# A change to a kernel

A Trainium2 kernel in raw Bass. Each change is traced through the code before it is run; then its result is given, and at the end why.

## The inputs

From the reference program:

~~~python
kernel_name = 'mk_seq_postln_d1_jaxref_r4_cf2db9'
_drawn_inputs = setup_inputs
def setup_inputs(seed: int=0):
    np.random.seed(seed)
    _w = jnp.asarray
    def _L0_attn_setup():
        import jax, jax.numpy as jnp
        import numpy as np
        B, L, D, H = (4, 256, 256, 16)
        HD = D // H
        MAX_LEN = 256
        SCALE = HD ** 0.5
        def _rel_idx(seq_len):
            r = jnp.arange(seq_len)
            dist = r[None, :] - r[:, None]
            return jnp.clip(dist, -MAX_LEN, MAX_LEN) + MAX_LEN
        key = jax.random.key(seed)
        ks = jax.random.split(key, 7)
        sd = 1.0 / np.sqrt(D)
        x = jax.random.normal(ks[0], (B, L, D), dtype=jnp.float32)
        Wq = jax.random.normal(ks[1], (D, D), dtype=jnp.float32) * sd
        Wk = jax.random.normal(ks[2], (D, D), dtype=jnp.float32) * sd
        Wv = jax.random.normal(ks[3], (D, D), dtype=jnp.float32) * sd
        Wo = jax.random.normal(ks[4], (D, D), dtype=jnp.float32) * sd
        pek = jax.random.normal(ks[5], (2 * MAX_LEN + 1, HD), dtype=jnp.float32) / np.sqrt(HD)
        pev = jax.random.normal(ks[6], (2 * MAX_LEN + 1, HD), dtype=jnp.float32) / np.sqrt(HD)
        return {'x': x, 'Wq': Wq, 'Wk': Wk, 'Wv': Wv, 'Wo': Wo, 'pek': pek, 'pev': pev}
    _L0_attn_in = _L0_attn_setup()
    def _L0_ffn_setup():
        import jax, jax.numpy as jnp
        import numpy as np
        DIM = 256
        HIDDEN = 768
        SCALE = 1.0 / 127.0
        def _dequant(w_int, dtype):
            return w_int.astype(dtype) * jnp.asarray(SCALE, dtype)
        key = jax.random.key(seed)
        k_x, k_g, k_u, k_d = jax.random.split(key, 4)
        x = jax.random.normal(k_x, (4, 512, DIM), dtype=jnp.float32)
        w_gate = jax.random.randint(k_g, (HIDDEN, DIM), -127, 128, dtype=jnp.int32)
        w_up = jax.random.randint(k_u, (HIDDEN, DIM), -127, 128, dtype=jnp.int32)
        w_down = jax.random.randint(k_d, (DIM, HIDDEN), -127, 128, dtype=jnp.int32)
        return {'x': x, 'w_gate': w_gate, 'w_up': w_up, 'w_down': w_down}
    _L0_ffn_in = _L0_ffn_setup()
    _d = {'L0_attn_x': _L0_attn_in['x'], 'L0_attn_Wq': _L0_attn_in['Wq'], 'L0_attn_Wk': _L0_attn_in['Wk'], 'L0_attn_Wv': _L0_attn_in['Wv'], 'L0_attn_Wo': _L0_attn_in['Wo'], 'L0_attn_pek': _L0_attn_in['pek'], 'L0_attn_pev': _L0_attn_in['pev'], 'L0_ffn_w_gate': _L0_ffn_in['w_gate'], 'L0_ffn_w_up': _L0_ffn_in['w_up'], 'L0_ffn_w_down': _L0_ffn_in['w_down']}
    _x0 = _d['L0_attn_x']
    _d['L0_attn_x'] = jax.random.normal(jax.random.fold_in(jax.random.key(seed), 1), (16, 1024, 256), dtype=_x0.dtype)
    del _x0
    return _d
def setup_inputs(seed=0):
    import zlib
    import numpy as np
    out = dict(_drawn_inputs(seed))
    spreads = {}
    factors = {}
    for name, (base, spread) in spreads.items():
        noise = np.random.default_rng([zlib.crc32(name.encode()), seed]).standard_normal(out[name].shape)
        drawn = base * np.exp(spread * noise) if base else spread * noise
        out[name] = jnp.asarray(drawn.astype(out[name].dtype))
    for name, factor in factors.items():
        out[name] = (out[name] * factor).astype(out[name].dtype)
    return out
~~~

## The kernel

This version passes the check below. Parts that the changes do not touch are left out, as marked.

~~~python
from contextlib import ExitStack
import concourse.bass as bass
from concourse import mybir
ALU = mybir.AluOpType
ACT = mybir.ActivationFunctionType
F32 = mybir.dt.float32
BF16 = mybir.dt.bfloat16
I32 = mybir.dt.int32
AX = mybir.AxisListType
P = 128
HD = 16
MAXD = 256
GRP = 4
# ... lines 14 to 18 left out
ROWS = HD * len(TERMS_Q)
# ... lines 20 to 26 left out
def peeled(eng, n, body):
    body(0, True, n == 1)
    if n > 2:
        with eng.Fori(1, n - 1) as i:
# ... lines 31 to 36 left out
def project(nc, x, wq, wk, wv, pek, pev, qk_scr, v_scr):
# ... lines 38 to 40 left out
    with ExitStack() as ctx:
        sb = lambda n, s, d=F32: ctx.enter_context(nc.sbuf_tensor(n, s, d))
        ps = lambda n, s: ctx.enter_context(nc.psum_tensor(n, s, F32))
        sem = lambda n: ctx.enter_context(nc.semaphore(n))
        ident = sb("p_ident", [P, P])
# ... lines 46 to 55 left out
        tr_ps = ps("p_tr_ps", [P, 2, CHUNK])
        pr_ps = ps("p_pr_ps", [P, 2, CHUNK])
        v_ps = ps("p_v_ps", [P, 2, 2, dim])
        id_zero, id_ready = sem("p_id_zero"), sem("p_id_ready")
        w_loaded, w_tr, w_ready = sem("p_w_loaded"), sem("p_w_tr"), sem("p_w_ready")
        v_pad = sem("p_v_pad")
        x_loaded = [sem(f"p_x_loaded{i}") for i in range(2)]
        xt_mm, xt_ready = sem("p_xt_mm"), sem("p_xt_ready")
        pr_mm, full_ready = sem("p_pr_mm"), sem("p_full_ready")
        hi_ready, rest_ready, mid_ready, lo_ready = sem("p_hi"), sem("p_rest_ready"), sem("p_mid"), sem("p_lo")
        v_mm, v_ready = sem("p_v_mm"), sem("p_v_ready")
        part_saved = [sem(f"p_part_saved{i}") for i in range(4)]
        v_saved = [sem(f"p_v_saved{i}") for i in range(2)]
# ... lines 69 to 72 left out
        def _(sp):
            for i, w in enumerate((wq, wk, wv)):
# ... lines 75 to 109 left out
        def _(pool):
            pool.memset(ident[:, :], 0.0).then_inc(id_zero, 1)
            pool.wait_ge(id_zero, 1)
            pool.affine_select(out=ident[:, :], in_=ident[:, :], compare_op=ALU.not_equal, fill=1.0, base=0,
# ... lines 114 to 124 left out
        def _(pe):
            pe.wait_ge(id_ready, 1)
            pe.wait_ge(w_loaded, 16 * 6)
            for i in range(3):
                for c in range(2):
# ... lines 130 to 132 left out
                    for t in range(2):
                        mm = pe.transpose(tr_ps[:, n % 2, t * P:(t + 1) * P], w_in[:, i, t, c * P:(c + 1) * P], ident[:, :])
                    mm.then_inc(w_tr, 1)
            pe.wait_ge(w_ready, 6)
            def transposes(r, j):
                pe.wait_ge(x_loaded[j], 16 * (r + 1))
                for c in range(2):
                    for t in range(CT):
                        mm = pe.transpose(tr_ps[:, c, t * P:(t + 1) * P], x_in[:, j, t, c * P:(c + 1) * P], ident[:, :])
                    mm.then_inc(xt_mm, 1)
            transposes(0, 0)
            def body(r, first, last):
                for j in range(2):
                    pe.wait_ge(xt_ready, 2 * (2 * r + j) + 2)
                    for m in range(4):
# ... lines 148 to 150 left out
                        for c in range(2):
                            mm = pe.matmul(pr_ps[:, m % 2], w_t[:, m // 2, c, (m % 2) * P:(m % 2 + 1) * P],
                                           x_t[:, j, c], start=(c == 0), stop=(c == 1))
                        mm.then_inc(pr_mm, 1)
                    if j == 0 or not last:
                        transposes(r + j, 1 - j)
                    for h in range(2):
                        if j or not first:
                            pe.wait_ge(v_ready, 2 * (2 * r + j) + h - 1)
                        for t in range(2):
                            for c in range(2):
                                mm = pe.matmul(v_ps[:, h, t], x_t[:, j, c, (2 * h + t) * P:(2 * h + t + 1) * P],
                                               w_t[:, 2, c], start=(t == 0 and c == 0), stop=(c == 1),
                                               skip_group_check=True)
                        mm.then_inc(v_mm, 1)
            peeled(pe, n_iter, body)
        @block.scalar
        def _(act):
            for n in range(6):
# ... lines 170 to 174 left out
                act.activation(dst, src, ACT.Copy).then_inc(w_ready, 1)
            def take_x(r, j):
                for c in range(2):
                    act.wait_ge(xt_mm, 2 * (2 * r + j) + c + 1)
                    act.activation(x_t[:, j, c], tr_ps[:, c], ACT.Copy).then_inc(xt_ready, 1)
            take_x(0, 0)
            def body(r, first, last):
                for j in range(2):
                    def middle(m):
# ... lines 184 to 186 left out
                        act.activation(part(m, 1), rest[:, m % 2], ACT.Copy).then_inc(mid_ready, 1)
                    for m in range(4):
# ... lines 189 to 192 left out
                        if m < 2:
                            act.activation(full[:, m % 2], pr_ps[:, m % 2], ACT.Copy, scale=float(HD) ** -0.5) \
                                .then_inc(full_ready, 1)
                        else:
                            act.activation(full[:, m % 2], pr_ps[:, m % 2], ACT.Identity, bias=pe0[:, 0:1]) \
# ... lines 198 to 207 left out
        def _(dve):
# ... lines 209 to 222 left out
                            .then_inc(rest_ready, 1)
                    for h in range(2):
                        dve.wait_ge(v_mm, 2 * (2 * r + j) + h + 1)
                        if j or not first:
                            dve.wait_ge(v_saved[h], 16 * 4 * (2 * r + j))
                        dve.tensor_tensor(
                            v_out[:, h, :, :, 0:HD].rearrange("p t h c -> p (t h) c"),
                            v_ps[:, h].rearrange("p t (h c) -> p (t h) c", c=HD),
                            pv0[:, :].unsqueeze(1).to_broadcast([P, 2 * dim // HD, HD]), ALU.add).then_inc(v_ready, 1)
            peeled(dve, n_iter, body)
def attention(nc, qk_scr, v_scr, pek, pev, attn):
    n_iter, groups, width, seq = attn.shape
    QB = seq // P
# ... lines 236 to 243 stand in the diff
    BIAS_W = B_OWN + GRP * MAXD
    X_OLD, X_RAW, X_OWN, X_STEP = 0, WIDE, ROW + WIDE + BAND, WIDE + P
    PROB_W = X_OWN + GRP * MAXD
    with ExitStack() as ctx:
        sb = lambda n, s, d=F32: ctx.enter_context(nc.sbuf_tensor(n, s, d))
        ps = lambda n, s: ctx.enter_context(nc.psum_tensor(n, s, F32))
        sem = lambda n: ctx.enter_context(nc.semaphore(n))
        sem2 = lambda n: [sem(f"{n}{i}") for i in range(2)]
        bias_scr = nc.dram_tensor("bias_scr", (4, P + P * WIDE), F32).ap()
        prob_scr = nc.dram_tensor("prob_scr", (4, P * WIDE), F32).ap()
        ident = sb("a_ident", [P, P])
        pk_in = sb("a_pk_in", [HD, MAXD + 1])
        pk_diff = sb("a_pk_diff", [HD, MAXD])
# ... lines 257 to 261 left out
        pv = sb("a_pv", [P, 2, VW])
        q_s = sb("a_q", [P, 2, GRP, seq], BF16)
        k_s = sb("a_k", [P, 2, GRP, seq], BF16)
        v_s = sb("a_v", [P, 2, QB, GRP, VW])
        b_out = sb("a_b_out", [P, 2, GRP, MAXD])
        bias = sb("a_bias", [P, 2, BIAS_W])
        neg_s = sb("a_neg_s", [P, 2, BAND])
        far_neg = sb("a_far_neg", [P, GRP])
        neg_max = sb("a_neg_max", [P, GRP])
        far = [sb(f"a_far{i}", [P, GRP, n * P]) for i, n in enumerate((QB - 3, 1))]
        prob = sb("a_prob", [P, 4, PROB_W])
        wide0 = sb("a_wide0", [P, P + GRP * P])
        older = sb("a_older", [P, GRP + 1, P])
        none = sb("a_none", [P, GRP + 1, P])
        p_t = [sb(f"a_p_t{i}", [P, GRP, n * P]) for i, n in enumerate((QB, QB // 2))]
        band = sb("a_band", [P, 2, GRP, MAXD])
        band_t = sb("a_band_t", [P, 2, GRP, MAXD])
# ... lines 279 to 285 stand in the diff
        pool_turn, dve_turn = sem("a_pool_turn"), sem("a_dve_turn")
        qk_loaded, v_loaded = sem2("a_qk_loaded"), sem2("a_v_loaded")
        b_mm, b_evac = sem("a_b_mm"), sem("a_b_evac")
        b_saved, b_loaded = sem2("a_b_saved"), sem2("a_b_loaded")
        qk_mm, far_max, max_ready, exp_ready = sem("a_qk_mm"), sem("a_far_max"), sem("a_max_ready"), sem("a_exp_ready")
        old_masked, own_masked = sem("a_old_masked"), sem("a_own_masked")
        older_ready, wide_ready = sem("a_older_ready"), sem("a_wide_ready")
        p_saved, p_loaded = [sem(f"a_p_saved{i}") for i in range(4)], sem2("a_p_loaded")
        t_mm, r_mm = sem("a_t_mm"), sem("a_r_mm")
# ... lines 295 to 306 stand in the diff
            return ORDER[k % QB]
        def near(qb):
            return min(qb + 1, 3)
        def spread(first, step, n):
            return bass.AP(first.tensor, first.offset, [first.ap[0], [step, n], first.ap[-1]])
        def slots(tile, at, n):
            return spread(tile[:, at:at + P], MAXD, n)
        def near_bias(par, h, n):
            at = B_OLD + h * MAXD + (3 - n) * B_STEP
            return spread(bias[:, par, at:at + P], B_STEP, n)
        def near_prob(k, h, n):
            if q_block(k) == 0:
                return wide0[:, (h + 1) * P:(h + 2) * P].unsqueeze(1)
            at = X_OLD + h * MAXD + (3 - n) * X_STEP
            return spread(prob[:, k % 4, at:at + P], X_STEP, n)
        def prob_block(k, h, b):
            qb = q_block(k)
            if qb == 0:
                return wide0[:, (h + 1) * P:(h + 2) * P]
            if b <= qb - 3:
                return far[k % 2][:, h, b * P:(b + 1) * P]
            at = X_OLD + h * MAXD + (b - qb + 2) * X_STEP
            return prob[:, k % 4, at:at + P]
        def wide_prob(k):
            return prob[:, k % 4, X_RAW:X_RAW + WIDE] if q_block(k) else wide0[:, :]
        def run_of(qb):
            return ROW if qb else GRP * P
        def moved_bias(k):
            return b_out[:, k % 2].rearrange("p h j -> p (h j)")[:, 0:run_of(q_block(k))]
        def moved_band(k):
            return band[:, k % 2].rearrange("p h j -> p (h j)")[:, 0:run_of(q_block(k))]
        def band_block(k, h, n):
            if q_block(k) == 0:
                return moved_band(k)[:, h * P:(h + 1) * P]
            return band[:, k % 2, h, n * P:(n + 1) * P]
        def first_j(qb):
            return P if qb == 0 else 0
        def upto(per_tile, r, k):
            whole = sum(per_tile(q_block(t)) for t in range(TILES))
            return r * whole + (k // TILES) * whole + sum(per_tile(q_block(t)) for t in range(k % TILES))
        def t_banks(qb):
            return [range(b, min(b + 4, qb + 1)) for b in range(0, qb + 1, 4)]
        def t_engine(qb, u, i):
            return ("dve", "act")[i if qb >= 4 else u % 2]
        def band_engine(i):
            return ("dve", "act")[i]
        def t_done(eng, r, k, u, i):
            banks = lambda qb: [(h, b) for h in range(GRP) for b in range(len(t_banks(qb))) if t_engine(qb, h, b) == eng]
            of_tile = banks(q_block(k))
            return upto(lambda qb: len(banks(qb)), r, k) + (len(of_tile) if i < 0 else of_tile.index((u, i)) + 1)
        def t_made(r, k, u):
            return upto(lambda qb: GRP * len(t_banks(qb)), r, k) + (u + 1) * len(t_banks(q_block(k)))
        def pair(r, k):
            return 16 * (QB * r + k // 2 + 1)
        def quad(r, k):
            return 16 * (QB // 2 * r + k // 4 + 1)
        def valid(kk, first, last):
            return (kk >= 0 or not first) and (kk < TILES or not last)
        def plan(k, first, last):
            jobs = []
# ... lines 367 to 378 stand in the diff
            back = 0
            while not users and back < 4:
                back += 1
# ... lines 382 to 393 stand in the diff
            return range(-LEAD if first else 0, TILES + (DEPTH - 1 if last else 0))
        def ahead(k, u, last):
# ... lines 396 to 412 stand in the diff
                    if valid(kk - 2, first, last):
                        eng.wait_ge(o_mm, TILES * r + kk - 1)
                    copy(band_t[:, par, 2 * i:2 * i + 2, j:], by_head).then_inc(r_evac[i], 1)
                if kind == "bias" and name == "act":
                    eng.wait_ge(b_mm, 2 * (TILES * r + kk) + i + 1)
                    if i == 0 and valid(kk - 2, first, last):
                        eng.wait_ge(b_saved[par], pair(r, kk - 2))
                    half = run_of(q_block(kk)) // 2
                    dst = moved_bias(kk)[:, i * half:(i + 1) * half].rearrange("p (h j) -> p h j", h=2)
                    copy(dst, by_head).then_inc(b_evac, 1)
        @block.sync
        def _(sp):
            sp.dma_start(pk_in[:, :], pek[0:MAXD + 1, :].rearrange("j d -> d j"),
# ... lines 426 to 434 left out
            def load_v(r, g):
                sp.dma_start(v_s[:, g].rearrange("p b h c -> p b (h c)"),
# ... lines 437 to 440 left out
            for i, part in enumerate(TERMS_K):
# ... lines 442 to 448 left out
            def body(r, first, last):
                r_prev, r_next = r - 1, r + 1
                for k in steps(first, last):
                    ok = lambda kk: valid(kk, first, last)
                    T = TILES * r + k
                    if k >= 0 and ok(k - 2):
                        par = k % 2
                        if ok(k - 4):
                            sp.wait_ge(r_mm, 2 * (T - 4) + 2)
                        sp.wait_ge(set_ready, SET)
                        sp.wait_ge(p_saved[(k - 2) % 4], quad(r, k - 2))
                        n = run_of(q_block(k - 2))
                        src = bass.AP(prob_scr.tensor, (k - 2) % 4 * P * WIDE + 1, [[n + P + 1, P], [1, n]])
                        sp.dma_start(moved_band(k - 2), src).then_inc(p_loaded[par], 16)
                    if k >= 0 and ok(k - 1):
                        sp.wait_ge(wide_ready, T)
                        n = run_of(q_block(k - 1)) + P
                        rows = prob_scr[(k - 1) % 4, 0:P * n].rearrange("(q c) -> q c", c=n)
                        sp.dma_start(rows, wide_prob(k - 1)).then_inc(p_saved[(k - 1) % 4], 16)
                    if ok(k + LEAD):
                        par = (k + LEAD) % 2
                        sp.wait_ge(b_evac, 2 * TILES * r + 2 * (k + LEAD) + 2)
                        n = run_of(q_block(k + LEAD))
                        rows = bias_scr[(k + LEAD) % 4, P:P + P * (n + P)].rearrange("(q c) -> q c", c=n + P)
                        sp.dma_start(rows[:, 0:n], moved_bias(k + LEAD)).then_inc(b_saved[par], 16)
                    if k + 2 >= 0 and ok(k + 2):
                        par, slot = k % 2, (k + 2) % 4
                        if ok(k):
                            sp.wait_ge(max_ready, 4 * T + 4)
                            sp.wait_ge(set_ready, SET)
                        sp.wait_ge(b_saved[par], pair(r, k + 2))
                        qb = q_block(k + 2)
                        n, at = (WIDE, P - 1) if qb else (GRP * P, 2 * P - 1)
                        src = bass.AP(bias_scr.tensor, slot * (P + P * WIDE) + at, [[run_of(qb) + P - 1, P], [1, n]])
                        sp.dma_start(bias[:, par, B_RAW:B_RAW + n], src).then_inc(b_loaded[par], 16)
                    g_next = k // QB + 1
                    if 0 <= k < TILES and (g_next == 1 or not last):
                        if k % QB == 0:
                            if ok(k - 1):
                                sp.wait_ge(qk_mm, 4 * TILES * r + 4 * k)
                        if k % QB < len(LOADS):
                            load_qk(r_next if g_next == 2 else r, g_next % 2, LOADS[k % QB])
                        if k % QB == 4:
# ... lines 492 to 503 stand in the diff
                sp.wait_ge(stored[par], 16 * QB * n_iter)
                sp.wait_ge(b_saved[par], 16 * QB * n_iter)
            for slot in range(4):
                sp.wait_ge(p_saved[slot], 16 * QB // 2 * n_iter)
        @block.gpsimd
        def _(pool):
            fills = ((pv[:, :, HD:VW], 0.0), (prob[:, :, :], 0.0), (wide0[:, :], 0.0), (older[:, :, :], 0.0),
                     (none[:, :, :], 0.0))
            for n, (tile, number) in enumerate(fills):
                if n:
                    pool.wait_ge(set_ready, n)
                pool.memset(tile, number).then_inc(set_ready, 1)
            pool.wait_ge(set_ready, SET)
            pool.memset(ident[:, :], 0.0).then_inc(id_zero, 1)
            pool.wait_ge(id_zero, 1)
            pool.affine_select(out=ident[:, :], in_=ident[:, :], compare_op=ALU.not_equal, fill=1.0, base=0,
# ... lines 520 to 522 left out
            def widen(r, k, first, last):
                qb, T, p = q_block(k), TILES * r + k, prob[:, k % 4]
                pool.wait_ge(exp_ready, 4 * T + 4)
                if valid(k - 1, first, last):
                    pool.wait_ge(wide_ready, T)
# ... lines 528 to 537 left out
            def mask(r, k):
                par, qb = k % 2, q_block(k)
                pool.wait_ge(b_loaded[par], pair(r, k))
                pool.sem_inc(pool_turn, 1)
                if qb >= 2:
                    pool.affine_select(out=slots(bias[:, par], B_OLD, GRP), in_=slots(bias[:, par], B_RAW, GRP),
                                       compare_op=ALU.is_gt, fill=zero, base=0, pattern=per_head, channel_multiplier=-1) \
                        .then_inc(old_masked, 1)
                raw = slots(bias[:, par], B_RAW + MAXD, GRP) if qb else spread(bias[:, par, B_RAW:B_RAW + P], P, GRP)
                pool.affine_select(out=slots(bias[:, par], B_OWN, GRP), in_=raw,
                                   compare_op=ALU.is_ge, fill=neg, base=0, pattern=[[0, GRP], [-1, P]],
                                   channel_multiplier=1).then_inc(own_masked, 1)
            def body(r, first, last):
                for k in steps(first, last):
                    if k >= 0 and valid(k - 1, first, last):
                        widen(r, k - 1, first, last)
                    if k + 1 >= 0 and valid(k + 1, first, last):
                        mask(r, k + 1)
            written_out(n_iter, body)
        @block.tensor
        def _(pe):
# ... lines 559 to 564 stand in the diff
                if not (first and 4 * k + u < 2):
                    pe.wait_ge(exp_ready, unit - 1)
                for c in range(0, (qb + 1) * P, 512):
                    e = min(c + 512, (qb + 1) * P)
                    mm = pe.matmul(s_ps[:, u % 2, c:e], q_s[0:ROWS, g, u, qb * P:(qb + 1) * P],
                                   k_s[0:ROWS, g, u, c:e], start=True, stop=True)
                mm.then_inc(qk_mm, 1)
            def biases(r, k, c, bank):
                g, qb = (k // QB) % 2, q_block(k)
                if k % QB == 0 and c == 0:
                    pe.wait_ge(qk_loaded[g], 16 * 6 * (r + k // TILES + 1))
                j = first_j(qb)
                for h in range(2):
                    mm = pe.matmul(bank[:, h * MAXD + j:(h + 1) * MAXD],
                                   q_s[0:ROWS, g, 2 * c + h, qb * P:(qb + 1) * P], pk[0:ROWS, j:],
                                   start=(h == 0), stop=True, skip_group_check=True)
                mm.then_inc(b_mm, 1)
            def values(r, k, part, first, last):
                g, qb, par = (k // QB) % 2, q_block(k), k % 2
                n = len(VALUE_SLOTS)
                if part == 0:
                    for name in ("act", "dve"):
# ... lines 587 to 598 stand in the diff
                par = k % 2
                for i in range(2):
# ... lines 601 to 608 stand in the diff
                    ok = lambda kk: valid(kk, first, last)
                    jobs = plan(k, first, last)
                    for u in range(GRP):
                        if ahead(k, u, last):
                            scores(r, *ahead(k, u, last), first, last)
                        at, back = VALUE_SLOTS[-1]
# ... lines 615 to 621 stand in the diff
                            before = bank_user_before(k, pos, first, last)
                            if before:
                                wait_evac(pe, r, before)
# ... lines 625 to 634 stand in the diff
                                for n in range(4):
                                    if (n % 2) * P >= first_j(q_block(kk)):
                                        mm = pe.transpose(bank[:, n * P:(n + 1) * P],
# ... lines 638 to 645 stand in the diff
            written_out(n_iter, body)
        @block.scalar
        def _(act):
            act.wait_ge(set_ready, SET)
            def body(r, first, last):
                for k in steps(first, last):
                    ok = lambda kk: valid(kk, first, last)
                    T = TILES * r + k
                    for u in range(GRP):
                        if 0 <= k < TILES:
                            par, qb = k % 2, q_block(k)
                            lo = max(0, qb - 2) * P
                            w = (qb + 1) * P - lo
                            if ok(k - 2):
                                act.wait_ge(t_mm, t_made(r, k - 2, u))
                            if u == 0 and ok(k - 4):
                                act.wait_ge(p_saved[k % 4], quad(r, k - 4))
                            act.wait_ge(max_ready, 4 * T + u + 1)
                            e = act.activation(near_prob(k, u, near(qb)),
                                               neg_s[:, u % 2, 0:w].rearrange("p (b c) -> p b c", c=P), ACT.Exp,
                                               bias=neg_max[:, u:u + 1], scale=-1.0)
                            if lo:
                                e = act.activation(far[par][:, u, 0:lo], s_ps[:, u % 2, 0:lo], ACT.Exp,
# ... lines 669 to 682 stand in the diff
            dve.tensor_tensor(pv[:, :, 0:HD], pv_in[:, :, :], pv_0[:, :].unsqueeze(1).to_broadcast([P, 2, HD]),
                              ALU.subtract).then_inc(pv_ready, 1)
            dve.wait_ge(pk_step, 1)
            dve.tensor_copy(pk_parts[:, 0], pk_diff[:, :]).then_inc(pk_step, 1)
            dve.wait_ge(pk_step, 2)
            dve.tensor_tensor(pk_rest[:, :], pk_diff[:, :], pk_parts[:, 0], ALU.subtract).then_inc(pk_step, 1)
            dve.wait_ge(pk_step, 3)
            dve.tensor_copy(pk_parts[:, 1], pk_rest[:, :]).then_inc(pk_step, 1)
            dve.wait_ge(pk_step, 4)
            dve.tensor_tensor(pk_parts[:, 2], pk_rest[:, :], pk_parts[:, 1], ALU.subtract).then_inc(pk_step, 1)
            def maximum(r, k, u):
                par, qb, T = k % 2, q_block(k), TILES * r + k
                lo = max(0, qb - 2) * P
                w = (qb + 1) * P - lo
                dve.wait_ge(qk_mm, 4 * T + u + 1)
                if u == 0:
                    dve.wait_ge(own_masked, T + 1)
# ... lines 700 to 703 left out
                    dve.tensor_reduce(far_neg[:, u:u + 1], s_ps[:, u % 2, 0:lo], AX.X, ALU.max,
                                      negate=True).then_inc(far_max, 1)
                    dve.wait_ge(far_max, GRP * upto(lambda b: int(b >= 3), r, k) + u + 1)
                    begin = far_neg[:, u:u + 1]
                dve.sem_inc(dve_turn, 1)
                by_block = lambda t: t.rearrange("p (b c) -> p b c", c=P)
                dve.tensor_tensor_reduce(by_block(neg_s[:, u % 2, 0:w]), by_block(s_ps[:, u % 2, lo:lo + w]),
                                         near_bias(par, u, near(qb)), -1.0, begin, ALU.add, ALU.min,
                                         accum_out=neg_max[:, u:u + 1]).then_inc(max_ready, 1)
            def body(r, first, last):
                for k in steps(first, last):
                    ok = lambda kk: valid(kk, first, last)
                    T = TILES * r + k
                    for u in range(GRP):
# ... lines 718 to 723 stand in the diff
    hid = wg.shape[0]
    HC = hid // P
    assert dim == 2 * P and HC == 6 and seq == 2 * CHUNK
    x_d, o_d = (t.rearrange("b (c t p) d -> b c p t d", p=P, t=CT) for t in (x, out))
    a_d = attn.rearrange("r g p t -> r (g p) t").rearrange("r (h w d) t -> r w h d t", w=2, d=HD)
    with ExitStack() as ctx:
        sb = lambda n, s, d=F32: ctx.enter_context(nc.sbuf_tensor(n, s, d))
        ps = lambda n, s: ctx.enter_context(nc.psum_tensor(n, s, F32))
        sem = lambda n: ctx.enter_context(nc.semaphore(n))
        ident = sb("f_ident", [P, P])
        wo_in = sb("f_wo_in", [P, 2, dim])
        w_int = sb("f_w_int", [P, 2, HC, dim], I32)
        wd_int = sb("f_wd_int", [P, 2, hid], I32)
        wo_t = sb("f_wo_t", [P, 2, dim])
# ... lines 738 to 758 left out
        tr_ps = ps("f_tr_ps", [P, 2, CHUNK])
        y_ps = ps("f_y_ps", [P, 2, 2, dim])
        g_ps = ps("f_g_ps", [P, 2, CHUNK])
        u_ps = ps("f_u_ps", [P, 2, CHUNK])
        id_zero, id_ready, const_ready = sem("f_id_zero"), sem("f_id_ready"), sem("f_const_ready")
        w_loaded, w_cast, w_tr, w_ready = sem("f_w_loaded"), sem("f_w_cast"), sem("f_w_tr"), sem("f_w_ready")
        in_loaded = [sem(f"f_in_loaded{i}") for i in range(2)]
        inv_ready, at_ready = sem("f_inv_ready"), sem("f_at_ready")
        y_mm, y_taken = sem("f_y_mm"), sem("f_y_taken")
        d_mm, d_taken = sem("f_d_mm"), sem("f_d_taken")
        stat = [sem(f"f_stat{k}") for k in range(2)]
        ln_step = [sem(f"f_ln_step{k}") for k in range(2)]
        normed = [sem(f"f_normed{k}") for k in range(2)]
        zt_mm, zt_ready = sem("f_zt_mm"), sem("f_zt_ready")
        g_mm, g_ready, h_ready = sem("f_g_mm"), sem("f_g_ready"), sem("f_h_ready")
        stored = [sem(f"f_stored{i}") for i in range(2)]
# ... lines 775 to 787 left out
        def _(sp):
            sp.dma_start(wo_in[:, :, :], wo.rearrange("(t p) d -> p t d", p=P)).then_inc(w_loaded, 16)
            for i, w in enumerate((wg, wu)):
# ... lines 791 to 800 left out
            def body(r, first, last):
                for j in range(2):
# ... lines 803 to 807 left out
                    sp.dma_start(o_d[r, j], o_out[:, j]).then_inc(stored[j], 16)
            peeled(sp, nb, body)
            for j in range(2):
                sp.wait_ge(stored[j], 16 * nb)
        @block.gpsimd
        def _(pool):
            pool.memset(ident[:, :], 0.0).then_inc(id_zero, 1)
            pool.wait_ge(id_zero, 1)
            pool.affine_select(out=ident[:, :], in_=ident[:, :], compare_op=ALU.not_equal, fill=1.0, base=0,
# ... lines 817 to 850 left out
        def _(pe):
# ... lines 852 to 854 left out
            for n, (_, pieces) in enumerate(weight_jobs()):
                if n >= 2:
                    pe.wait_ge(w_ready, n - 1)
                for t, piece in enumerate(pieces):
                    mm = pe.transpose(tr_ps[:, n % 2, t * P:(t + 1) * P], piece, ident[:, :])
                mm.then_inc(w_tr, 1)
            pe.wait_ge(w_ready, n + 1)
            def attn_output(c):
                pe.wait_ge(at_ready, 2 * c + 2)
                for b in range(2):
                    for t in range(2):
                        for k in range(2):
                            mm = pe.matmul(y_ps[:, b, t], a_t[:, k, (2 * b + t) * P:(2 * b + t + 1) * P], wo_t[:, k],
                                           start=(t == 0 and k == 0), stop=(k == 1), skip_group_check=True)
                    mm.then_inc(y_mm, 1)
            def z_transposes(j, c):
                for t in range(CT):
                    pe.wait_ge(normed[0], 4 * c + t + 1)
                    for k in range(2):
                        mm = pe.transpose(tr_ps[:, k, t * P:(t + 1) * P], z[:, j, t, k * P:(k + 1) * P], ident[:, :])
                        if t == CT - 1:
                            mm.then_inc(zt_mm, 1)
            attn_output(0)
            z_transposes(0, 0)
            def body(r, first, last):
                for j in range(2):
                    c = 2 * r + j
                    more = j == 0 or not last
                    def hidden(m):
# ... lines 884 to 886 left out
                        for ps_, i in ((g_ps, 0), (u_ps, 1)):
                            for k in range(2):
                                mm = pe.matmul(ps_[:, m % 2], w_t[:, i, k, m * P:(m + 1) * P], z_t[:, k],
                                               start=(k == 0), stop=(k == 1))
                        mm.then_inc(g_mm, 1)
# ... lines 892 to 903 left out
                    for m in range(HC):
                        if more and m == HC - 1:
                            z_transposes(1 - j, c + 1)
                        for b in range(2):
                            for t in range(2):
                                if b == 0 and t == 0:
                                    pe.wait_ge(h_ready, HC * c + m + 1)
                                mm = pe.matmul(y_ps[:, b, t], h_t[:, m, (2 * b + t) * P:(2 * b + t + 1) * P],
                                               wd_t[:, m], start=(m == 0 and t == 0), stop=(m == HC - 1),
                                               skip_group_check=True)
                            if m == HC - 1:
                                mm.then_inc(d_mm, 1)
            peeled(pe, nb, body)
        @block.scalar
        def _(act):
            for n, (dst, pieces) in enumerate(weight_jobs()):
                act.wait_ge(w_tr, n + 1)
                act.activation(dst, tr_ps[:, n % 2, 0:P * len(pieces)], ACT.Copy).then_inc(w_ready, 1)
            def take(mm, ready, dst, c):
                for k in range(2):
                    act.wait_ge(mm, 2 * c + k + 1)
                    act.activation(dst[:, k], tr_ps[:, k], ACT.Copy).then_inc(ready, 1)
# ... lines 926 to 939 left out
        def _(dve):
# ... lines 941 to 944 left out
            def residual(mm, taken, dst, other, c):
                for b in range(2):
                    dve.wait_ge(mm, 2 * c + b + 1)
# ... lines 948 to 975 left out
            def body(r, first, last):
                for j in range(2):
# ... lines 978 to 992 left out
                    if not first:
                        dve.wait_ge(stored[j], 16 * r)
                    norm(1, c, x2, d_taken, o_out[:, j], None if last else (lambda: invert(j, r + 2, 0)))
            peeled(dve, nb, body)
def build(nc, x, wq, wk, wv, wo, pek, pev, wg, wu, wd, out):
# ... lines 998 to 1000 left out
    attn = nc.dram_tensor("attn_scr", (nb * 2, 2, P, seq), F32).ap()
    project(nc, x, wq, wk, wv, pek, pev, qk_scr, v_scr)
    attention(nc, qk_scr, v_scr, pek, pev, attn)
    feed_forward(nc, x, attn, wo, wg, wu, wd, out)
_INS = ["L0_attn_x", "L0_attn_Wq", "L0_attn_Wk", "L0_attn_Wv", "L0_attn_Wo", "L0_attn_pek", "L0_attn_pev",
        "L0_ffn_w_gate", "L0_ffn_w_up", "L0_ffn_w_down"]
def kernel(**inputs):
# ... lines 1008 to 1013 left out
    for name in _INS:
        a = _np.ascontiguousarray(inputs[name])
        arrays[f"in_{name}"] = a
        args.append(nc.dram_tensor(f"in_{name}", a.shape, _mybir.dt.from_np(a.dtype), kind="ExternalInput").ap())
    out = nc.dram_tensor("out_0", inputs["L0_attn_x"].shape, _mybir.dt.float32, kind="ExternalOutput").ap()
# ... lines 1019 to 1021 left out
~~~

## The check

Each version is built for the chip and then run in the instruction-level simulator with its race detector on. The run must end, and the outputs must be finite and agree with the reference within bounds. A version can fail by a data race, a semaphore race, a deadlock, NaN or inf, wrong values, a read of memory that it has not written, or a refusal by the build. The simulator fills memory that was never written with NaN and refuses most reads of bytes that still belong to an earlier tile.

## Change 1, to the kernel above

~~~diff
--- before.py
+++ after.py
@@ -236,8 +236,9 @@
     TILES = 2 * QB
     RING = 3
     LEAD = 3
-    DEPTH = 4
+    DEPTH = 5
     SET = 5
+    OUT = 4
     VW = 2 * HD
     assert QB == 8 and groups == 2 and width == GRP * VW and BAND == 3 * P
     B_OLD, B_RAW, B_OWN, B_STEP = 0, ROW - P, 2 * ROW, ROW
@@ -279,7 +280,7 @@
         o_t = sb("a_o_t", [P, 2, P])
         s_ps = ps("a_s_ps", [P, 2, seq])
         t_ps = ps("a_t_ps", [P, RING, 512])
-        o_ps = ps("a_o_ps", [P, 512])
+        o_ps = ps("a_o_ps", [P, OUT, P])
         id_zero, id_ready, set_ready = sem("a_id_zero"), sem("a_id_ready"), sem("a_set_ready")
         pe_loaded, pk_step, pk_placed, pv_ready = sem("a_pe_loaded"), sem("a_pk_step"), sem("a_pk_placed"), sem("a_pv_ready")
         pad_saved = sem("a_pad_saved")
@@ -295,12 +296,14 @@
         t_evac = {"act": sem("a_t_evac_act"), "dve": sem("a_t_evac_dve")}
         r_evac = sem2("a_r_evac")
         pv_mm, o_mm, o_evac = sem("a_pv_mm"), sem("a_o_mm"), sem("a_o_evac")
+        o_clear, o_zero = sem("a_o_clear"), sem("a_o_zero")
         stored = sem2("a_stored")
         block = ctx.enter_context(nc.Block())
         BIAS_SLOTS = (0, 2)
-        BAND_SLOTS = ((3, 2), (0, 3))
-        VALUE_SLOTS = ((2, 2), (3, 2), (0, 3))
-        REL_SLOT = (1, 3)
+        P_LAG = 2
+        BAND_SLOTS = ((1, 3), (2, 3))
+        VALUE_SLOTS = ((3, 1), (0, 2), (1, 2))
+        REL_SLOT = (3, 3)
         LOADS = ((0, 0),), ((1, 0),), ((0, 1), (0, 2)), ((1, 1), (1, 2))
         ORDER = (7, 3, 6, 2, 5, 1, 4, 0)
         def q_block(k):
@@ -367,12 +370,13 @@
             ok = lambda kk: valid(kk, first, last)
             for u in range(GRP):
                 if ok(k + LEAD) and u in BIAS_SLOTS:
-                    jobs.append(("bias", u, k + LEAD, BIAS_SLOTS.index(u)))
-                if ok(k - 1):
-                    jobs += [("p", u, k - 1, i) for i in range(len(t_banks(q_block(k - 1))))]
+                    jobs.append(("bias", u, k + LEAD, BIAS_SLOTS.index(u), None))
+                kp, head = k + (u - P_LAG) // GRP, (u - P_LAG) % GRP
+                if ok(kp):
+                    jobs += [("p", u, kp, i, head) for i in range(len(t_banks(q_block(kp))))]
                 for i, (at, back) in enumerate(BAND_SLOTS):
                     if u == at and ok(k - back):
-                        jobs.append(("band", u, k - back, i))
+                        jobs.append(("band", u, k - back, i, None))
             return jobs
         def bank_user_before(k, pos, first, last):
             users = plan(k, first, last)[pos % RING:pos:RING]
@@ -382,12 +386,12 @@
                 users = plan(k - back, first, last)[pos % RING::RING]
             return users[-1] if users else None
         def wait_evac(eng, r, job):
-            kind, u, kk, i = job
+            kind, _, kk, i, head = job
             if kind == "band":
                 eng.wait_ge(r_evac[i], TILES * r + kk + 1)
             elif kind == "p":
-                who = t_engine(q_block(kk), u, i)
-                eng.wait_ge(t_evac[who], t_done(who, r, kk, u, i))
+                who = t_engine(q_block(kk), head, i)
+                eng.wait_ge(t_evac[who], t_done(who, r, kk, head, i))
             else:
                 eng.wait_ge(b_evac, 2 * (TILES * r + kk) + i + 1)
         def steps(first, last):
@@ -396,17 +400,17 @@
             k, u = k + (u + 1) // GRP, (u + 1) % GRP
             return (k, u) if k >= 0 and (k < TILES or not last) else None
         def read_out(eng, copy, name, r, k, u, first, last):
-            for pos, (kind, uu, kk, i) in enumerate(plan(k, first, last)):
+            for pos, (kind, uu, kk, i, head) in enumerate(plan(k, first, last)):
                 if uu != u:
                     continue
                 par, bank, j = kk % 2, t_ps[:, pos % RING], first_j(q_block(kk))
                 by_head = bank.rearrange("p (h j) -> p h j", h=2)[:, :, j:]
-                if kind == "p" and t_engine(q_block(kk), u, i) == name:
+                if kind == "p" and t_engine(q_block(kk), head, i) == name:
                     blocks = t_banks(q_block(kk))[i]
-                    eng.wait_ge(t_mm, t_made(r, kk, u) - len(t_banks(q_block(kk))) + i + 1)
+                    eng.wait_ge(t_mm, t_made(r, kk, head) - len(t_banks(q_block(kk))) + i + 1)
                     if valid(kk - 2, first, last):
                         eng.wait_ge(pv_mm, TILES * r + kk - 1)
-                    copy(p_t[par][:, u, blocks[0] * P:(blocks[-1] + 1) * P], bank[:, 0:len(blocks) * P]) \
+                    copy(p_t[par][:, head, blocks[0] * P:(blocks[-1] + 1) * P], bank[:, 0:len(blocks) * P]) \
                         .then_inc(t_evac[name], 1)
                 if kind == "band" and band_engine(i) == name:
                     eng.wait_ge(r_mm, 2 * (TILES * r + kk) + i + 1)
@@ -492,12 +496,12 @@
                             if ok(k - 5):
                                 sp.wait_ge(o_mm, T - 4)
                             load_v(r_next if g_next == 2 else r, g_next % 2)
-                    if k >= 0 and ok(k - 3):
-                        par = (k - 3) % 2
-                        qb, g = q_block(k - 3), ((k - 3) % TILES) // QB
+                    if k >= 0 and ok(k - 4):
+                        par = k % 2
+                        qb, g = q_block(k - 4), ((k - 4) % TILES) // QB
                         if not ok(k + LEAD):
-                            sp.wait_ge(o_evac, T - 2)
-                        row = attn[r_prev if k < 3 else r]
+                            sp.wait_ge(o_evac, T - 3)
+                        row = attn[r_prev if k < 4 else r]
                         sp.dma_start(row[g, :, qb * P:(qb + 1) * P], o_t[:, par]).then_inc(stored[par], 16)
             written_out(n_iter, body)
             for par in range(2):
@@ -559,6 +563,7 @@
             pe.wait_ge(id_ready, 1)
             pe.wait_ge(pk_placed, 16 * len(TERMS_K))
             pe.wait_ge(pv_ready, 1)
+            pe.wait_ge(o_clear, 1)
             def scores(r, k, u, first, last):
                 g, qb = (k // QB) % 2, q_block(k)
                 unit = 4 * (TILES * r + k) + u
@@ -587,12 +592,13 @@
                         pe.wait_ge(t_evac[name], t_done(name, r, k, 0, -1))
                     if k % QB == 0:
                         pe.wait_ge(v_loaded[g], 16 * (r + k // TILES + 1))
-                    if valid(k - 1, first, last):
-                        pe.wait_ge(o_evac, TILES * r + k)
+                    if valid(k - OUT, first, last):
+                        pe.wait_ge(o_zero, TILES * r + k - OUT + 1)
                 for j in range((qb + 1) * part // n, (qb + 1) * (part + 1) // n):
                     for h in range(GRP):
-                        mm = pe.matmul(o_ps[h * VW:(h + 1) * VW, 0:P], v_s[:, g, j, h],
-                                       p_t[par][:, h, j * P:(j + 1) * P], start=(j == 0), stop=False)
+                        mm = pe.matmul(o_ps[h * VW:(h + 1) * VW, k % OUT], v_s[:, g, j, h],
+                                       p_t[par][:, h, j * P:(j + 1) * P], start=False, stop=False,
+                                       skip_group_check=True)
                 if part == n - 1:
                     mm.then_inc(pv_mm, 1)
             def relative(r, k):
@@ -601,8 +607,8 @@
                     pe.wait_ge(r_evac[i], TILES * r + k + 1)
                 for n in range(first_j(q_block(k)) // P, 2):
                     for h in range(GRP):
-                        mm = pe.matmul(o_ps[h * VW:(h + 1) * VW, 0:P], pv[:, n], band_t[:, par, h, n * P:(n + 1) * P],
-                                       start=False, stop=(n == 1))
+                        mm = pe.matmul(o_ps[h * VW:(h + 1) * VW, k % OUT], pv[:, n], band_t[:, par, h, n * P:(n + 1) * P],
+                                       start=False, stop=(n == 1), skip_group_check=True)
                 mm.then_inc(o_mm, 1)
             def body(r, first, last):
                 for k in steps(first, last):
@@ -615,7 +621,7 @@
                         if u == at and ok(k - back) and k >= 0:
                             values(r, k - back, len(VALUE_SLOTS) - 1, first, last)
                         for pos, job in enumerate(jobs):
-                            kind, uu, kk, i = job
+                            kind, uu, kk, i, head = job
                             if uu != u:
                                 continue
                             bank = t_ps[:, pos % RING]
@@ -625,10 +631,10 @@
                             if kind == "bias":
                                 biases(r, kk, i, bank)
                             elif kind == "p":
-                                pe.wait_ge(exp_ready, 4 * (TILES * r + kk) + u + 1)
+                                pe.wait_ge(exp_ready, 4 * (TILES * r + kk) + head + 1)
                                 for n, b in enumerate(t_banks(q_block(kk))[i]):
                                     mm = pe.transpose(bank[:, n * P:(n + 1) * P],
-                                                      prob_block(kk, u, b), ident[:, :])
+                                                      prob_block(kk, head, b), ident[:, :])
                                 mm.then_inc(t_mm, 1)
                             else:
                                 pe.wait_ge(p_loaded[kk % 2], pair(r, kk))
@@ -638,8 +644,8 @@
                                                           band_block(kk, 2 * i + n // 2, n % 2),
                                                           ident[:, :])
                                 mm.then_inc(r_mm, 1)
-                        if (u, 3) == REL_SLOT and ok(k - 3) and k >= 0:
-                            relative(r, k - 3)
+                        if u == REL_SLOT[0] and ok(k - REL_SLOT[1]) and k >= 0:
+                            relative(r, k - REL_SLOT[1])
                         for part, (at, back) in enumerate(VALUE_SLOTS[:-1]):
                             if u == at and ok(k - back) and k >= 0:
                                 values(r, k - back, part, first, last)
@@ -669,14 +675,15 @@
                                                    bias=neg_max[:, u:u + 1])
                             e.then_inc(exp_ready, 1)
                         read_out(act, lambda o, i: act.activation(o, i, ACT.Copy), "act", r, k, u, first, last)
-                        if u == 1 and ok(k - 3) and k >= 0:
-                            act.wait_ge(o_mm, T - 2)
-                            if ok(k - 5):
-                                act.wait_ge(stored[(k - 3) % 2], pair(r, k - 5))
-                            act.activation(o_t[:, (k - 3) % 2], o_ps[:, 0:P], ACT.Copy).then_inc(o_evac, 1)
+                        if u == 0 and ok(k - 4) and k >= 0:
+                            act.wait_ge(o_mm, T - 3)
+                            if ok(k - 6):
+                                act.wait_ge(stored[k % 2], pair(r, k - 6))
+                            act.activation(o_t[:, k % 2], o_ps[:, k % OUT], ACT.Copy).then_inc(o_evac, 1)
             written_out(n_iter, body)
         @block.vector
         def _(dve):
+            dve.memset(o_ps[:, :, :], 0.0).then_inc(o_clear, 1)
             dve.wait_ge(pe_loaded, 16 * 3)
             dve.wait_ge(set_ready, SET)
             dve.tensor_scalar(pk_diff[:, :], pk_in[:, 1:MAXD + 1], pk_in[:, 0:1], None, ALU.subtract).then_inc(pk_step, 1)
@@ -718,6 +725,9 @@
                         if ahead(k, u, last):
                             maximum(r, *ahead(k, u, last))
                         read_out(dve, dve.tensor_copy, "dve", r, k, u, first, last)
+                        if u == 1 and k % 2 and k >= 0 and ok(k - 1 - OUT) and ok(k - 1):
+                            dve.wait_ge(o_evac, T - OUT + 1)
+                            dve.memset(o_ps[:, (k - 1) % OUT:(k - 1) % OUT + 2], 0.0).then_inc(o_zero, 2)
             written_out(n_iter, body)
 def feed_forward(nc, x, attn, wo, wg, wu, wd, out):
     nb, seq, dim = x.shape
~~~

### Trace

1. The hunks in order.
 - Constants: `DEPTH` 4→5, new `OUT = 4`.
 - `o_ps` goes from `[P, 512]` to `[P, OUT, P]`.
 - New semaphores `o_clear` and `o_zero`. `BAND_SLOTS`, `VALUE_SLOTS` and `REL_SLOT` move, and `P_LAG = 2` is new.
 - `plan` gives 5-tuples with a `head`. `wait_evac` and `read_out` follow.
 - SP stores tile k-4 from `o_t[:, k % 2]`.
 - PE waits `o_clear`, then `o_zero`. `values` and `relative` write slot `k % OUT` with `start=False`.
 - ACT evacuates tile k-4 at u=0. DVE clears the bank at the start, then slot pairs at u=1 of odd steps.

2. Size and operand legality. 4 × 128 fp32 is 2048 bytes per partition, one bank, as before. `s_ps` takes 4 banks, `t_ps` 3 and `o_ps` 1, so 8 in all. The memsets are fp32 from VectorE into PSUM, which is legal. Each head writes 32 partitions from 0, 32, 64 or 96, which is one quadrant per head.

3. Do the accumulation bits break without `start`? The Trainium skill's PSUM page states that on trn2 a VectorE memset to 0.0, with no `first_mm` on any matmul, gives the right sum whether a bit is set or clear. All matmuls into `o_ps` now have `start=False`, and the first slots are cleared before `pe.wait_ge(o_clear, 1)` passes. Had one tile kept `start=True`, it would have cleared the bits of all four slots; none does. The values are sound.

4. Is each slot cleared before reuse? DVE at r=0:
 - k=3: `ok(-2)` is false.
 - k=5: it waits `o_evac` ≥ 5-4+1 = 2 (tiles 0 and 1), clears slots 0 and 1, and `o_zero` = 2.
 - k=7: it waits `o_evac` ≥ 4, clears slots 2 and 3, and `o_zero` = 4.
 - k=15: it clears slots 2 and 3 for tiles 14 and 15, and `o_zero` = 12.

 Tile 4 waits `o_zero` ≥ 1 and tile 5 waits ≥ 2, both met by 2. Tile 15 needs 12. In the next iteration k=1 has T=17, waits `o_evac` ≥ 14 (tiles up to 13, in slots 0 and 1), and makes 14. Tile 16 needs 13. In the last iteration k=17 fails `ok(16)`. The counts agree.

5. The p jobs. At step k, u=0,1 give tile k-1 heads 2,3, and u=2,3 give tile k heads 0,1. Successive heads of one tile therefore stay in order, and `t_made` and `t_done` with `head` count correctly. The write to `p_t[k % 2]` waits `pv_mm` ≥ T-1, which is tile k-2. Its last value part is issued at step k, u=1, before the job at u=2. PE waits `exp_ready` ≥ 4T+head+1. ACT produces head 0 at u=0 and head 1 at u=1 of step k, so no cycle forms.

6. Values of tile k. Part 0 comes at step k+1, u=3, after the jobs of heads 2 and 3. Parts 1 and 2 come at step k+2, u=0 and u=1. The part-0 wait on both `t_evac` totals covers all heads. The `o_zero` it needs comes from DVE at u=1 of step k+1 at the latest.

7. Band and relative. Band jobs of tile k-3 are at u=1 and u=2, and relative is at u=3 of the same step, after them. SP loads tile k-3's band at its step k-1. SP's reload of `band` waits `r_mm` ≥ 2(T-4)+2, satisfied by PE step k-1. `band_t` reuse waits `o_mm` of tile kk-2. All closed.

8. Output and drain. Relative of tile k-4 runs at PE step k-1, u=3. ACT at step k, u=0 waits `o_mm` ≥ T-3, which is that tile. The store uses the same parity. `pair(r, k - 6)` is the earlier tile of that parity. `row` takes `r_prev` for k<4. The steps reach k=19 in the last trip, which stores tile 15. SP's implied wait through `b_evac` of the u=2 bias follows the u=0 evacuation on ACT's in-order queue. The v reload waits `o_mm` ≥ T-4, which at step 4 covers the old group's last tile.

9. The bank ring. `users` searches within the step and then earlier steps by the same `pos % RING`. Evacuation counts follow plan order. The drain at k=17 and k=18 has only two band jobs, at positions 0 and 1, and each finds the previous band there. No fault.

10. Who touches the `o_ps` bank at the same time? Before, `pe.wait_ge(o_evac, TILES * r + k)` kept PE out until ACT had read, so one engine at a time used the bank. Now take k=6, r=0. ACT waits `o_mm` ≥ 3 and reads `o_ps[:, 2]` (tile 2) over all partitions. PE signalled that `o_mm` at step 5, u=3. It next issues part 0 of tile 4 into slot 0, where `o_zero` ≥ 1 was met at step 5, and then part 1 of tile 4 at step 6, u=0. Nothing makes either wait for `o_evac` ≥ 3: the first `o_zero` past 2 comes at k=7 and is asked for only by tile 6.

11. Could another wait separate them? Between `relative(2)` and part 0 of tile 4 there are only the `t_evac` waits and `o_zero`. Those `t_evac` increments come from ACT read-outs at step 5, u≤1, earlier than its step 6 evacuation. PE's write and ACT's read thus become ready together, in the same bank and all four quadrants but at different columns.

12. DVE adds a second pair. At k=7, u=1 it waits `o_evac` ≥ 4 and memsets slots 2 and 3. PE meanwhile does parts 1 and 2 of tile 5 in slot 1 at step 7, u=0 and u=1. No PE wait names this `o_zero` until tile 6 at u=3, and the memset waits for no `pv_mm`. This also pairs two writers in one bank unordered.

13. Is that harmless because the bytes differ? The PSUM page states that TensorE writing while ScalarE or VectorE accesses the same bank and quadrant raises `PSUM_COLLISION` even at disjoint columns, and must be guarded by bank × quadrant. The check counts a bank conflict as a data race. Whether its detector works at that grain for disjoint bytes is not shown by the printed lines.

14. Weighing. Slot counts, accumulation bits, drain and cross-engine waits all hold, so wrong values and deadlock are unlikely. The fault found is the shared bank. It is met first at step 4, u=0, where ACT reads slot 0 (tile 0) while PE goes on with tile 2 in slot 2, and then with DVE's clears from k=5. The forecast is a PSUM bank conflict reported as a data race. The main doubt is that the detector may compare bytes only, in which case the version passes.

Verdict before the run: it fails with a data race (chance of passing: 41 in 100).

### Result

The version failed with a data race.

~~~text
PsumBankConflict: PSUM bank conflict (core 0): Activation READ(a_o_ps) and the earlier PE WRITE(a_o_ps) both use PSUM bank 7, partitions 0-31, and nothing orders them: the earlier instruction is PE instruction #1000 and engine Activation is only synchronized with PE instructions through #992.
Prior Instruction I-13485 :  PE Matmult out=[dt.float32@a_o_ps_set+256:[[512, 32], [1, 128]]] in=[dt.float32@a_p_t0_set+384:[[4096, 128], [1, 128]], dt.float32@a_v_set+384:[[2048, 128], [1, 32]]] start_tensor_calc=False stop_tensor_calc=False tile_size=(128, 32) tile_position=(0, 0) 
Current Instruction I-58479 : ACT Activation wait:S[a_o_mm]>=1 out=[dt.float32@a_o_t_set:[[256, 128], [1, 128]]] in=[dt.float32@a_o_ps_set:[[512, 128], [1, 128]], 0, 1, 0] func=ActivationFunctionType.Copy  update:S[a_o_evac]++1
~~~

## Trying a fix

Steps 10, 12 and 14 found this. PE #1000, writing slot 2 (tile 2, key block 3), meets Activation's slot 0 read, synchronized only through #992. A repair must separate PE, ACT and DVE; the PE gap between part 2 and `relative` serves both reads and clears.

~~~diff
--- before.py
+++ after.py
@@ -602,5 +602,9 @@
                 if part == n - 1:
                     mm.then_inc(pv_mm, 1)
-            def relative(r, k):
+            def relative(r, k, first, last):
+                if valid(k - 1, first, last):
+                    pe.wait_ge(o_evac, TILES * r + k)
+                if k % 2 == 0 and valid(k - 2, first, last) and valid(k + 2, first, last):
+                    pe.wait_ge(o_zero, TILES * r + k)
                 par = k % 2
                 for i in range(2):
@@ -646,5 +650,5 @@
                                 mm.then_inc(r_mm, 1)
                         if u == REL_SLOT[0] and ok(k - REL_SLOT[1]) and k >= 0:
-                            relative(r, k - REL_SLOT[1])
+                            relative(r, k - REL_SLOT[1], first, last)
                         for part, (at, back) in enumerate(VALUE_SLOTS[:-1]):
                             if u == at and ok(k - back) and k >= 0:
@@ -676,6 +680,8 @@
                             e.then_inc(exp_ready, 1)
                         read_out(act, lambda o, i: act.activation(o, i, ACT.Copy), "act", r, k, u, first, last)
-                        if u == 0 and ok(k - 4) and k >= 0:
+                        if u == 1 and ok(k - 4) and k >= 0:
                             act.wait_ge(o_mm, T - 3)
+                            if ok(k - 2):
+                                act.wait_ge(pv_mm, T - 1)
                             if ok(k - 6):
                                 act.wait_ge(stored[k % 2], pair(r, k - 6))
~~~

ACT reads after part 2 of tile k-2, DVE clears after that read, and `relative` of tile k-3 waits for both before PE writes again. Step 5 gives `o_evac` 2 and `o_zero` 2; step 17 has no clear and no such wait. The read at u=1 still precedes the u=2 bias read-out on which SP relies. The risk is a cycle or a drain count; `ok(k - 2)` drops the unreachable `pv_mm` wait. A fault hidden behind the first conflict is the larger doubt. Chance of passing: 84 in 100.

The patched version passed the check.

The pass confirms that the bank's users are now ordered, though it was not run on a chip. The patch cures the fault and keeps the four slots, the deeper pipeline and the clears. It gives up overlap of PE writes with the read or clear of another slot. "Steps 10, 12" overstates: step 12's own pair was already ordered. No run tested either wait in `relative` or the ACT hunk alone, and no further place shows.

## Why change 1 failed

The deciding rule, in the checker's message and the Trainium skill's PSUM page, is ordering per bank and quadrant, not per byte. Before the change, `pe.wait_ge(o_evac, TILES * r + k)` in `values` kept PE out of the bank until ACT had read the previous tile, and no DVE clear touched it. By that page a chip is harmed too: disjoint columns raise `PSUM_COLLISION` and colliding reads mostly return wrong data.

The trace in hindsight. The forecast of a bank conflict was right; step 14 named the reported pair.

Step 9 is false in "each finds the previous band there". At k=17, position 1, the previous user is the p job of tile 15, head 3; the plan at k=16 is p, p, band, band.

Step 10 is false in "asked for only by tile 6": tile 7 waits `o_zero` ≥ 4, which needs the same k=7 memset.

Step 11 is false for part 0 of tile 4, which is ordered before the read. At step 6, u=0, ACT's bias read-out waits `b_mm` before the evacuation, and PE issues that bias job after part 0. Part 1, issued after the bias job, is unordered with the read. Step 11 is also wrong to give all of those `t_evac` increments to ACT: the `dve` ones come from DVE's read-outs, which does not change the result.

Step 12 is false in the pair it names. Before the k=7 memset, DVE's `read_out` at u=1 waits `r_mm` for band job 0 of tile 4, which PE issues after parts 1 and 2 of tile 5. What stays unordered with the memset is `relative` of tile 4 at step 7, u=3, ahead of tile 6's `o_zero` wait. No run reported a memset pair; the patched version keeps the memsets and makes `relative` wait for them.

Step 13's doubt is settled: the checker reports disjoint columns of one bank.

To carry over. When a PSUM tensor is cut into slots so that tiles can overlap, count the slots per 2 KiB bank; slots sharing a bank and quadrant still need every read, write and memset by different engines ordered by a wait.
